# Cross-attention query operand: ordering of the GPSIMD half-copies and slot reuse of the QA ring

A Trainium2 kernel in raw Bass, reviewed for correctness before it was run.

## The reference

~~~python
import numpy as np
import jax
import jax.numpy as jnp
def _softmax(x, axis=-1):
    return jax.nn.softmax(x, axis=axis)
def _gelu(x):
    return jax.nn.gelu(x, approximate=True)
def _silu(x):
    return jax.nn.silu(x)
def _sigmoid(x):
    return jax.nn.sigmoid(x)
def _layernorm(x, axis=-1, eps=1e-05):
    m = jnp.mean(x, axis=axis, keepdims=True)
    v = jnp.var(x, axis=axis, keepdims=True)
    return (x - m) / jnp.sqrt(v + eps)
def _scatter_add(tgt, idx, src, axis=0):
    return tgt.at[idx].add(src)
def _segment_sum(src, seg, n):
    return jax.ops.segment_sum(src, seg, n)
kernel_name = 'mk_decoder_postln_d1_seqx_r8_7aa371'
def setup_inputs(seed: int=0):
    np.random.seed(seed)
    _w = jnp.asarray
    def _rec_inputs():
        import jax
        import jax.numpy as jnp
        _rk = jax.random.key(seed)
        x = -0.0002928 + 1 * jax.random.normal(jax.random.fold_in(_rk, 1), (2, 256, 256), jnp.float32)
        _lenS = 256 - jax.random.randint(jax.random.fold_in(_rk, 7), (2,), 0, max(1, 256 // 4) + 1, jnp.int32)
        _lenS2 = 512 - jax.random.randint(jax.random.fold_in(_rk, 8), (2,), 0, max(1, 512 // 4) + 1, jnp.int32)
        _ctx_512P = jax.random.normal(jax.random.fold_in(_rk, 11), (2, 16, 64), jnp.float32)
        _ctx_512c = jax.random.dirichlet(jax.random.fold_in(_rk, 511), 0.3 * jnp.ones((16,), jnp.float32), (2, 512))
        _ctx_512t = jnp.einsum('bsk,bkd->bsd', _ctx_512c, _ctx_512P)
        _ctx_512t = _ctx_512t * jax.lax.rsqrt(jnp.mean(jnp.square(_ctx_512t)) + 1e-12) * 0.953939
        ctx_512 = 0.000227908 + 0.99994 * (_ctx_512t + 0.3 * jax.random.normal(jax.random.fold_in(_rk, 611), (2, 512, 64), jnp.float32))
        return (x, ctx_512)
    x, ctx_512 = _rec_inputs()
    def _L0_attn_setup():
        import jax, jax.numpy as jnp
        import numpy as np
        import math
        H = 256
        NH = 16
        HD = H // NH
        LAT = 64
        B, S = (2, 256)
        ROPE_DIM = H // 4
        def _rope_cos_sin(seq_len, dim, base=10000.0):
            inv_freq = 1.0 / base ** (jnp.arange(0, dim, 2, dtype=jnp.float32) / dim)
            t = jnp.arange(seq_len, dtype=jnp.float32)
            freqs = jnp.outer(t, inv_freq)
            emb = jnp.concatenate([freqs, freqs], -1)
            return (jnp.cos(emb), jnp.sin(emb))
        def _apply_rotary(x, cos, sin):
            h = x.shape[-1] // 2
            x1, x2 = (x[..., :h], x[..., h:])
            return jnp.concatenate([x1 * cos - x2 * sin, x1 * sin + x2 * cos], -1)
        key = jax.random.key(seed)
        ks = jax.random.split(key, 8)
        def lin(k, out_d, in_d):
            k1, k2 = jax.random.split(k)
            return (jax.random.normal(k1, (out_d, in_d), jnp.float32) * 0.02, jax.random.normal(k2, (out_d,), jnp.float32) * 0.02)
        Wq_down, bq_down = lin(ks[0], LAT, H)
        Wkv_down, bkv_down = lin(ks[1], LAT, H)
        Wq_up, bq_up = lin(ks[2], H // 2, LAT)
        Wk_up, bk_up = lin(ks[3], H // 2, LAT)
        Wv_up, bv_up = lin(ks[4], H, LAT)
        Wo, bo = lin(ks[5], H, H)
        hidden_states = jax.random.normal(ks[6], (B, S, H), jnp.float32)
        return dict(hidden_states=hidden_states, Wq_down=Wq_down, bq_down=bq_down, Wkv_down=Wkv_down, bkv_down=bkv_down, Wq_up=Wq_up, bq_up=bq_up, Wk_up=Wk_up, bk_up=bk_up, Wv_up=Wv_up, bv_up=bv_up, Wo=Wo, bo=bo)
    _L0_attn_all = _L0_attn_setup()
    _L0_attn_in = {k: v for k, v in _L0_attn_all.items() if k in ('Wq_down', 'bq_down', 'Wkv_down', 'bkv_down', 'Wq_up', 'bq_up', 'Wk_up', 'bk_up', 'Wv_up', 'bv_up', 'Wo', 'bo')}
    del _L0_attn_all
    def _L0_xattn_setup():
        import jax, jax.numpy as jnp
        import numpy as np
        B, S, L = (2, 128, 128)
        DIM_Q, H, K, D_C, D_CQ, R = (256, 16, 128, 64, 192, 64)
        def _rope_tables(seq_len, dim, dtype):
            inv_freq = 1.0 / 10000.0 ** (jnp.arange(0, dim, 2, dtype=dtype) / dim)
            t = jnp.arange(seq_len, dtype=dtype)
            freqs = t[:, None] * inv_freq[None, :]
            sin = jnp.repeat(jnp.sin(freqs), 2, axis=-1)
            cos = jnp.repeat(jnp.cos(freqs), 2, axis=-1)
            return (sin, cos)
        def _rotate_half(x):
            h = x.shape[-1] // 2
            return jnp.concatenate([-x[..., h:], x[..., :h]], axis=-1)
        key = jax.random.key(seed)
        ks = jax.random.split(key, 8)
        s_in = 1.0 / np.sqrt(DIM_Q)
        s_k = 1.0 / np.sqrt(K)
        s_cq = 1.0 / np.sqrt(D_CQ)
        s_c = 1.0 / np.sqrt(D_C)
        return {'hidden_q': jax.random.normal(ks[0], (B, S, DIM_Q), jnp.float32), 'kv_c': jax.random.normal(ks[1], (B, L, D_C), jnp.float32), 'Wq': jax.random.normal(ks[2], (H * K, DIM_Q), jnp.float32) * s_in, 'w_kc_q': jax.random.normal(ks[3], (H, K, D_CQ), jnp.float32) * s_k, 'w_kc_kv': jax.random.normal(ks[4], (H, K, D_C), jnp.float32) * s_k, 'W_qr': jax.random.normal(ks[5], (H, D_CQ, R), jnp.float32) * s_cq / np.sqrt(R), 'W_kr': jax.random.normal(ks[6], (H, D_C, R), jnp.float32) * s_c, 'Wo': jax.random.normal(ks[7], (DIM_Q, H * K), jnp.float32) * s_k}
    _L0_xattn_all = _L0_xattn_setup()
    _L0_xattn_in = {k: v for k, v in _L0_xattn_all.items() if k in ('Wq', 'w_kc_q', 'w_kc_kv', 'W_qr', 'W_kr', 'Wo')}
    del _L0_xattn_all
    def _L0_ffn_setup():
        import jax, jax.numpy as jnp
        import numpy as np
        NUM_EXPERTS = 8
        TOP_K = 2
        ROUTE_SCALE = 1.0
        DIM = 256
        HIDDEN = 128
        BATCH, SEQ = (4, 64)
        def _moe(x, gate, expert_bias, w1, w2, w3, shared_w1, shared_w2, shared_w3):
            bs, slen, dim = x.shape
            xt = x.reshape(-1, dim)
            scores = jax.nn.sigmoid((xt @ gate.T).astype(jnp.float32))
            _, sel = jax.lax.top_k(scores + expert_bias[None, :], TOP_K)
            top_scores = jnp.take_along_axis(scores, sel, axis=1) * ROUTE_SCALE
            flat_sel = sel.reshape(-1)
            order = jnp.argsort(flat_sel, stable=True)
            scores_sorted = top_scores.reshape(-1)[order]
            token_idx = order // TOP_K
            expert_ids = flat_sel[order]
            routed = xt[token_idx]
            routed = (routed.astype(jnp.float32) * scores_sorted[:, None]).astype(x.dtype)
            xb = routed.astype(jnp.bfloat16)
            out_r = jnp.zeros_like(routed)
            for e in range(NUM_EXPERTS):
                w1e = w1[e].astype(jnp.bfloat16)
                w2e = w2[e].astype(jnp.bfloat16)
                w3e = w3[e].astype(jnp.bfloat16)
                h = jax.nn.silu(xb @ w1e.T) * (xb @ w3e.T)
                oe = (h @ w2e.T).astype(routed.dtype)
                out_r = out_r + jnp.where((expert_ids == e)[:, None], oe, 0.0)
            hs = jax.nn.silu(xt @ shared_w1.T) * (xt @ shared_w3.T)
            out = hs @ shared_w2.T
            out = out.at[token_idx].add(out_r)
            return out.reshape(bs, slen, dim)
        key = jax.random.key(seed)
        ks = jax.random.split(key, 9)
        s = 0.02
        return {'x': jax.random.normal(ks[0], (BATCH, SEQ, DIM), jnp.float32), 'gate': jax.random.normal(ks[1], (NUM_EXPERTS, DIM), jnp.float32) * s, 'expert_bias': jnp.zeros((NUM_EXPERTS,), jnp.float32), 'w1': jax.random.normal(ks[2], (NUM_EXPERTS, HIDDEN, DIM), jnp.float32) * s, 'w2': jax.random.normal(ks[3], (NUM_EXPERTS, DIM, HIDDEN), jnp.float32) * s, 'w3': jax.random.normal(ks[4], (NUM_EXPERTS, HIDDEN, DIM), jnp.float32) * s, 'shared_w1': jax.random.normal(ks[5], (HIDDEN, DIM), jnp.float32) * s, 'shared_w2': jax.random.normal(ks[6], (DIM, HIDDEN), jnp.float32) * s, 'shared_w3': jax.random.normal(ks[7], (HIDDEN, DIM), jnp.float32) * s}
    _L0_ffn_all = _L0_ffn_setup()
    _L0_ffn_in = {k: v for k, v in _L0_ffn_all.items() if k in ('gate', 'expert_bias', 'w1', 'w2', 'w3', 'shared_w1', 'shared_w2', 'shared_w3')}
    del _L0_ffn_all
    return {'x': x, 'ctx_512': ctx_512, 'L0_attn_Wq_down': _L0_attn_in['Wq_down'], 'L0_attn_bq_down': _L0_attn_in['bq_down'], 'L0_attn_Wkv_down': _L0_attn_in['Wkv_down'], 'L0_attn_bkv_down': _L0_attn_in['bkv_down'], 'L0_attn_Wq_up': _L0_attn_in['Wq_up'], 'L0_attn_bq_up': _L0_attn_in['bq_up'], 'L0_attn_Wk_up': _L0_attn_in['Wk_up'], 'L0_attn_bk_up': _L0_attn_in['bk_up'], 'L0_attn_Wv_up': _L0_attn_in['Wv_up'], 'L0_attn_bv_up': _L0_attn_in['bv_up'], 'L0_attn_Wo': _L0_attn_in['Wo'], 'L0_attn_bo': _L0_attn_in['bo'], 'L0_xattn_Wq': _L0_xattn_in['Wq'], 'L0_xattn_w_kc_q': _L0_xattn_in['w_kc_q'], 'L0_xattn_w_kc_kv': _L0_xattn_in['w_kc_kv'], 'L0_xattn_W_qr': _L0_xattn_in['W_qr'], 'L0_xattn_W_kr': _L0_xattn_in['W_kr'], 'L0_xattn_Wo': _L0_xattn_in['Wo'], 'L0_ffn_gate': _L0_ffn_in['gate'], 'L0_ffn_expert_bias': _L0_ffn_in['expert_bias'], 'L0_ffn_w1': _L0_ffn_in['w1'], 'L0_ffn_w2': _L0_ffn_in['w2'], 'L0_ffn_w3': _L0_ffn_in['w3'], 'L0_ffn_shared_w1': _L0_ffn_in['shared_w1'], 'L0_ffn_shared_w2': _L0_ffn_in['shared_w2'], 'L0_ffn_shared_w3': _L0_ffn_in['shared_w3']}
def reference(x, ctx_512, L0_attn_Wq_down, L0_attn_bq_down, L0_attn_Wkv_down, L0_attn_bkv_down, L0_attn_Wq_up, L0_attn_bq_up, L0_attn_Wk_up, L0_attn_bk_up, L0_attn_Wv_up, L0_attn_bv_up, L0_attn_Wo, L0_attn_bo, L0_xattn_Wq, L0_xattn_w_kc_q, L0_xattn_w_kc_kv, L0_xattn_W_qr, L0_xattn_W_kr, L0_xattn_Wo, L0_ffn_gate, L0_ffn_expert_bias, L0_ffn_w1, L0_ffn_w2, L0_ffn_w3, L0_ffn_shared_w1, L0_ffn_shared_w2, L0_ffn_shared_w3):
    import jax
    import jax.numpy as jnp
    def _L0_attn_ref(hidden_states, Wq_down, bq_down, Wkv_down, bkv_down, Wq_up, bq_up, Wk_up, bk_up, Wv_up, bv_up, Wo, bo):
        import jax, jax.numpy as jnp
        import numpy as np
        import math
        H = 256
        NH = 16
        HD = H // NH
        LAT = 64
        B, S = (2, 256)
        ROPE_DIM = H // 4
        def _rope_cos_sin(seq_len, dim, base=10000.0):
            inv_freq = 1.0 / base ** (jnp.arange(0, dim, 2, dtype=jnp.float32) / dim)
            t = jnp.arange(seq_len, dtype=jnp.float32)
            freqs = jnp.outer(t, inv_freq)
            emb = jnp.concatenate([freqs, freqs], -1)
            return (jnp.cos(emb), jnp.sin(emb))
        def _apply_rotary(x, cos, sin):
            h = x.shape[-1] // 2
            x1, x2 = (x[..., :h], x[..., h:])
            return jnp.concatenate([x1 * cos - x2 * sin, x1 * sin + x2 * cos], -1)
        bsz, seq, _ = hidden_states.shape
        q_lat = hidden_states @ Wq_down.T + bq_down
        kv_lat = hidden_states @ Wkv_down.T + bkv_down
        cos, sin = _rope_cos_sin(seq, ROPE_DIM)
        q_half = q_lat @ Wq_up.T + bq_up
        q = jnp.concatenate([q_half, _apply_rotary(q_half, cos, sin)], -1)
        k_half = kv_lat @ Wk_up.T + bk_up
        k = jnp.concatenate([k_half, _apply_rotary(k_half, cos, sin)], -1)
        v = kv_lat @ Wv_up.T + bv_up
        q = q.reshape(bsz, seq, NH, HD).transpose(0, 2, 1, 3)
        k = k.reshape(bsz, seq, NH, HD).transpose(0, 2, 1, 3)
        v = v.reshape(bsz, seq, NH, HD).transpose(0, 2, 1, 3)
        scores = jnp.einsum('bhqd,bhkd->bhqk', q, k) / math.sqrt(HD)
        attn = jax.nn.softmax(scores, axis=-1)
        out = jnp.einsum('bhqk,bhkd->bhqd', attn, v)
        out = out.transpose(0, 2, 1, 3).reshape(bsz, seq, H)
        return out @ Wo.T + bo
    def _L0_xattn_ref(hidden_q, kv_c, Wq, w_kc_q, w_kc_kv, W_qr, W_kr, Wo):
        import jax, jax.numpy as jnp
        import numpy as np
        B, S, L = (2, 128, 128)
        DIM_Q, H, K, D_C, D_CQ, R = (256, 16, 128, 64, 192, 64)
        def _rope_tables(seq_len, dim, dtype):
            inv_freq = 1.0 / 10000.0 ** (jnp.arange(0, dim, 2, dtype=dtype) / dim)
            t = jnp.arange(seq_len, dtype=dtype)
            freqs = t[:, None] * inv_freq[None, :]
            sin = jnp.repeat(jnp.sin(freqs), 2, axis=-1)
            cos = jnp.repeat(jnp.cos(freqs), 2, axis=-1)
            return (sin, cos)
        def _rotate_half(x):
            h = x.shape[-1] // 2
            return jnp.concatenate([-x[..., h:], x[..., :h]], axis=-1)
        b, s, _ = hidden_q.shape
        l = kv_c.shape[1]
        q_hk = (hidden_q @ Wq.T).reshape(b, s, H, K)
        q_big = jnp.einsum('bshk,hkq->bshq', q_hk, w_kc_q)
        sin, cos = _rope_tables(l, D_C, kv_c.dtype)
        kv_rope = kv_c * cos[None] + _rotate_half(kv_c) * sin[None]
        q_r = jnp.einsum('bshq,hqr->bhsr', q_big, W_qr)
        k_r = jnp.einsum('bld,hdr->bhlr', kv_rope, W_kr)
        scores = jnp.einsum('bhsr,bhlr->bhsl', q_r, k_r)
        attn = jax.nn.softmax(scores, axis=-1)
        ctx_c = jnp.einsum('bhsl,bld->bhsd', attn, kv_rope)
        ctx_lat = jnp.einsum('bhsd,hkd->bshk', ctx_c, w_kc_kv)
        out = ctx_lat.reshape(b, s, H * K) @ Wo.T
        return out
    def _L0_ffn_ref(x, gate, expert_bias, w1, w2, w3, shared_w1, shared_w2, shared_w3):
        import jax, jax.numpy as jnp
        import numpy as np
        NUM_EXPERTS = 8
        TOP_K = 2
        ROUTE_SCALE = 1.0
        DIM = 256
        HIDDEN = 128
        BATCH, SEQ = (4, 64)
        def _moe(x, gate, expert_bias, w1, w2, w3, shared_w1, shared_w2, shared_w3):
            bs, slen, dim = x.shape
            xt = x.reshape(-1, dim)
            scores = jax.nn.sigmoid((xt @ gate.T).astype(jnp.float32))
            _, sel = jax.lax.top_k(scores + expert_bias[None, :], TOP_K)
            top_scores = jnp.take_along_axis(scores, sel, axis=1) * ROUTE_SCALE
            flat_sel = sel.reshape(-1)
            order = jnp.argsort(flat_sel, stable=True)
            scores_sorted = top_scores.reshape(-1)[order]
            token_idx = order // TOP_K
            expert_ids = flat_sel[order]
            routed = xt[token_idx]
            routed = (routed.astype(jnp.float32) * scores_sorted[:, None]).astype(x.dtype)
            xb = routed.astype(jnp.bfloat16)
            out_r = jnp.zeros_like(routed)
            for e in range(NUM_EXPERTS):
                w1e = w1[e].astype(jnp.bfloat16)
                w2e = w2[e].astype(jnp.bfloat16)
                w3e = w3[e].astype(jnp.bfloat16)
                h = jax.nn.silu(xb @ w1e.T) * (xb @ w3e.T)
                oe = (h @ w2e.T).astype(routed.dtype)
                out_r = out_r + jnp.where((expert_ids == e)[:, None], oe, 0.0)
            hs = jax.nn.silu(xt @ shared_w1.T) * (xt @ shared_w3.T)
            out = hs @ shared_w2.T
            out = out.at[token_idx].add(out_r)
            return out.reshape(bs, slen, dim)
        return _moe(x, gate, expert_bias, w1, w2, w3, shared_w1, shared_w2, shared_w3)
    x = _layernorm(x + _L0_attn_ref(x, L0_attn_Wq_down, L0_attn_bq_down, L0_attn_Wkv_down, L0_attn_bkv_down, L0_attn_Wq_up, L0_attn_bq_up, L0_attn_Wk_up, L0_attn_bk_up, L0_attn_Wv_up, L0_attn_bv_up, L0_attn_Wo, L0_attn_bo), axis=-1)
    x = _layernorm(x + _L0_xattn_ref(x, ctx_512, L0_xattn_Wq, L0_xattn_w_kc_q, L0_xattn_w_kc_kv, L0_xattn_W_qr, L0_xattn_W_kr, L0_xattn_Wo), axis=-1)
    x = _layernorm(x + _L0_ffn_ref(x, L0_ffn_gate, L0_ffn_expert_bias, L0_ffn_w1, L0_ffn_w2, L0_ffn_w3, L0_ffn_shared_w1, L0_ffn_shared_w2, L0_ffn_shared_w3), axis=-1)
    return x
_drawn_inputs = setup_inputs
def setup_inputs(seed=0):
    import zlib
    import numpy as np
    out = dict(_drawn_inputs(seed))
    spreads = {'L0_ffn_expert_bias': (0.0, 0.8)}
    factors = {'L0_attn_Wq_down': 8.0,
     'L0_attn_bq_down': 8.0,
     'L0_attn_Wkv_down': 8.0,
     'L0_attn_bkv_down': 8.0,
     'L0_attn_Wq_up': 8.0,
     'L0_attn_bq_up': 8.0,
     'L0_attn_Wk_up': 8.0,
     'L0_attn_bk_up': 8.0,
     'L0_attn_Wv_up': 8.0,
     'L0_attn_bv_up': 8.0,
     'L0_attn_Wo': 8.0,
     'L0_attn_bo': 18.75,
     'L0_ffn_gate': 8.0,
     'L0_ffn_w1': 8.0,
     'L0_ffn_w2': 8.0,
     'L0_ffn_w3': 8.0,
     'L0_ffn_shared_w1': 5.152,
     'L0_ffn_shared_w2': 5.145,
     'L0_ffn_shared_w3': 5.128}
    for name, (base, spread) in spreads.items():
        noise = np.random.default_rng([zlib.crc32(name.encode()), seed]).standard_normal(out[name].shape)
        drawn = base * np.exp(spread * noise) if base else spread * noise
        out[name] = jnp.asarray(drawn.astype(out[name].dtype))
    for name, factor in factors.items():
        out[name] = (out[name] * factor).astype(out[name].dtype)
    return out
~~~

## The kernel before

This version failed with a data race:

~~~text
RaceCondition: Serialization hazard (Pool instruction with Q7 core 0 writing SBUF partitions 64-79 then Pool instruction with Q7 core 4 writing SBUF partitions 64-79): the earlier instruction is Pool instruction #47 and engine Pool is only synchronized with Pool instructions through #46 when the current instruction issues; two Q7 cores both reading, or both writing, the same 16 SBUF partitions at the same time can corrupt data and hang the Pool engine (seen on trn2 hardware). Make the Pool engine wait for the earlier instruction's completion before it issues the current one.
Earlier instruction:
I-168 :  PL TensorCopy wait:S[qhi_sb]>=3 out=[dt.float32r@QA_set+164352:[[2560, 64], [1, 256]]] in=[dt.float32@QA_set+512:[[2560, 64], [1, 256]]]  update:S[qdup_sb]++1
Current instruction:
I-171 :  PL Memset out=[dt.float32@pick_f_set:[[8, 128], [1, 8]]] mode=Const constant=0  update:S[pick_set]++1
~~~

Parts that the change does not touch are left out, as marked.

~~~python
from contextlib import ExitStack
import concourse.bass as bass
from concourse import mybir
F32 = mybir.dt.float32
F32R = mybir.dt.float32r
BF16 = mybir.dt.bfloat16
ACT = mybir.ActivationFunctionType
ALU = mybir.AluOpType
AX = mybir.AxisListType
P = 128
D = 256
T = 512
NT = T // P
SEQ = 256
NH = 16
HD = 16
NQUAD = NH // 4
NPAIR = NH // 2
LK = 512
DC = 64
NKC = LK // P
NE = 8
EPS = 1e-5
KROWS = 3 * HD
NUNIT = 2 * NPAIR
NGRP = 2 * NQUAD
ALAG = 2
PK = 776
LATE_STACKS = [(0, 3), (1, 0), (1, 1), (1, 2)]
# ... lines 30 to 38 left out
PRODUCTS = product_slots()
SH = 792
LAG = 2
NQ = 2 * LAG + 1
JOBS = ([(0, -1)] + [(0, e) for e in range(4)] + [(1, -1)] + [(0, e) for e in range(4, NE)]
        + [(1, e) for e in range(NE)])
LAST0 = 9
def decoder_layer(nc, xT_in, pk_in, rope_in, spread_in, wE_in, wcT_in, wq_in, bv_up, xn_in, bo, wop_in, wu_in, sh_in,
                  kv_in, w13_in, w2_in, out):
    stack = ExitStack()
    with stack:
        def sb(name, shape, dt=F32, scope=stack):
            return scope.enter_context(nc.sbuf_tensor(name, shape, dt))
        def sem(name):
            return stack.enter_context(nc.semaphore(name))
# ... lines 54 to 59 left out
        cx.close()
        probs = sb("probs", [P, 2, NKC, 512])
        ident = sb("ident", [P, P])
        ones64 = sb("ones64", [P, DC])
# ... lines 64 to 71 left out
        U_sb = sb("U_sb", [P, NPAIR, D])
        kv_dup = sb("kv_dup", [P, 2 * NKC, 2, DC])
        KA = sb("KA", [P, 2 * LK], F32R)
        KB = sb("KB", [DC + 4, 2 * LK], F32R)
# ... lines 76 to 99 left out
        CT = sb("CT", [P, NQUAD, T], scope=early)
        CN = sb("CN", [P, NQUAD, T], scope=early)
# ... lines 102 to 113 left out
        QS = sb("QS", [P, NPAIR, T], F32R, scope=early)
        KS = sb("KS", [P, NPAIR, T], F32R, scope=early)
# ... lines 116 to 118 left out
        kv_scope = ExitStack()
        kvp = sb("kvp", [P, 2 * NKC + NKC + NKC, DC], scope=kv_scope)
        kv_tmp = sb("kv_tmp", [P, 2 * NKC, DC], scope=kv_scope)
        kv_scope.close()
        wu = sb("wu", [P, NH, D + DC], scope=early)
# ... lines 124 to 146 left out
        QA = sb("QA", [P, NQ, 2, SEQ], F32R, scope=late)
        QB = sb("QB", [DC + 4, NQ, 2, SEQ], F32R, scope=late)
# ... lines 149 to 154 left out
        ps = stack.enter_context(nc.psum_tensor("ps", [P, 8, 512], F32))
# ... lines 156 to 227 left out
        qlo_sb = sem("qlo_sb")
        qdup_sb = sem("qdup_sb")
        qzero = sem("qzero")
        xmax_ps = sem("xmax_ps")
# ... lines 232 to 235 left out
        xm_sb = sem("xm_sb")
        xexp_ps = sem("xexp_ps")
        xexp_sb = sem("xexp_sb")
        xadd_sb = sem("xadd_sb")
# ... lines 240 to 257 left out
        hid_sb = sem("hid_sb")
        down_done = sem("down_done")
        stored = sem("stored")
        block = stack.enter_context(nc.Block())
        @block.sync
        def _(sp):
            sp.dma_start(xT[:], xT_in).then_inc(ld_x, 16)
            sp.dma_start(pk[:], pk_in).then_inc(ld_pk, 16)
            sp.dma_start(spread_f[:], spread_in).then_inc(ld_spread, 16)
            sp.dma_start(rope[:], rope_in).then_inc(ld_rope, 16)
            def product_weights(g):
                pairs, hs = slice(2 * g, 2 * g + 2), slice(4 * g, 4 * g + 4)
                sp.dma_start(wE[:, pairs, :], wE_in[:, pairs, :]).then_inc(ld_wg[g], 16)
                sp.dma_start(wcT[:, hs], wcT_in[:, hs]).then_inc(ld_wg[g], 16)
                sp.dma_start(wq[:, hs, :], wq_in[:, hs, :]).then_inc(ld_wg[g], 16)
            product_weights(0)
            sp.dma_start(bv_row[:], bv_up.rearrange("(a n) -> a n", a=1).broadcast_to([P, D])).then_inc(ld_bv, 16)
            product_weights(1)
            product_weights(2)
            product_weights(3)
            sp.dma_start(x_nat[:], xn_in).then_inc(ld_xn, 16)
            sp.dma_start(bo_row[:], bo.rearrange("(a n) -> a n", a=1).broadcast_to([P, D])).then_inc(ld_bo, 16)
            sp.dma_start(WoPT[:], wop_in).then_inc(ld_wop, 16)
            sp.wait_ge(kv_rot, 10)
            for g in range(4):
                hs = slice(4 * g, 4 * g + 4)
                sp.dma_start(wu[:, hs, :], wu_in[:, hs, :]).then_inc(ld_wu[g], 16)
            sp.dma_start(sh[:], sh_in).then_inc(ld_sh, 16)
            out_rows = out.rearrange("b (u p) d -> p (b u) d", p=P)
            for t in range(NT):
                sp.wait_ge(norm_sb[2], t + 1)
                sp.dma_start(out_rows[:, t, :], y[:, t, :]).then_inc(stored, 16)
            sp.wait_ge(stored, 16 * NT)
        @block.gpsimd
        def _(pool):
            g = nc.gpsimd
            pool.dma_start(kvp[:], kv_in).then_inc(ld_kv, 16)
            g.memset(ident[:], 0.0).then_inc(consts, 1)
            pool.wait_ge(consts, 1)
            g.affine_select(out=ident[:], in_=ident[:], pattern=[[-1, P]], compare_op=ALU.not_equal, fill=1.0,
                            base=0, channel_multiplier=1).then_inc(consts, 1)
            g.memset(ones64[:], 1.0).then_inc(consts, 1)
            g.memset(eps_col[:], EPS).then_inc(consts, 1)
            g.memset(mhalf[:], -0.5).then_inc(consts, 1)
            g.memset(own_rows[:], 1.0).then_inc(mask_set, 1)
            pool.wait_ge(mask_set, 1)
            g.affine_select(out=own_rows[:], in_=own_rows[:], pattern=[[-2, 2]], compare_op=ALU.is_ge, fill=0.0,
                            base=0, channel_multiplier=1).then_inc(mask_set, 1)
            pool.wait_ge(mask_set, 2)
            g.affine_select(out=own_rows[:], in_=own_rows[:], pattern=[[2, 2]], compare_op=ALU.is_ge, fill=0.0,
                            base=1, channel_multiplier=-1).then_inc(mask_set, 1)
            g.memset(mpad[:], 0.0).then_inc(mpad_zero, 1)
            g.memset(V1[:], 0.0).then_inc(v_init, 1)
            pool.wait_ge(v_init, 1)
            g.memset(V1[:, :, :, HD:HD + 1], 1.0).then_inc(v_init, 1)
            pool.wait_ge(ld_spread, 16)
            g.tensor_copy(spread[:].rearrange("p a b c -> p (a b c)"), spread_f[:]).then_inc(spread_sb, 1)
            pool.wait_ge(ld_rope, 16)
            for kq in range(2):
                pool.wait_ge(half_sb, kq + 1)
                g.tensor_tensor(rtmp[:, kq, 1, :].rearrange("p (b t) -> p b t", b=2), dense[:, kq, 0, :].rearrange("p (b t) -> p b t", b=2),
                                rope[:, 0:1, :].broadcast_to([P, 2, SEQ]), ALU.mult).then_inc(rot_cos, 1)
            for kq in range(2):
                pool.wait_ge(rot_sin, kq + 1)
                pool.wait_ge(rot_cos, kq + 1)
                g.tensor_tensor(dense[:, kq, 1, :], rtmp[:, kq, 0, :], rtmp[:, kq, 1, :], ALU.add).then_inc(rot_sb, 1)
            pool.wait_ge(ld_kv, 16)
            for b in range(2):
                bs = slice(NKC * b, NKC * b + NKC)
                H = DC // 2
                g.tensor_tensor(kv_tmp[:, bs, 0:H], kv_raw[:, bs, H:DC], kvs_sb[:, :, 0:H], ALU.mult).then_inc(kv_rot, 1)
                g.tensor_tensor(kv_tmp[:, bs, H:DC], kv_raw[:, bs, 0:H], kvs_sb[:, :, H:DC], ALU.mult).then_inc(kv_rot, 1)
                g.tensor_tensor(kv_dup[:, bs, 0, :], kv_raw[:, bs, :], kvc_sb[:], ALU.mult).then_inc(kv_rot, 1)
                pool.wait_ge(kv_rot, 5 * b + 3)
                g.tensor_tensor(kv_dup[:, bs, 0, :], kv_dup[:, bs, 0, :], kv_tmp[:, bs, :], ALU.add).then_inc(kv_rot, 1)
                pool.wait_ge(kv_rot, 5 * b + 4)
                g.tensor_copy(kv_dup[:, bs, 1, :], kv_dup[:, bs, 0, :]).then_inc(kv_rot, 1)
            g.memset(sel[:], 0.0).then_inc(consts, 1)
            pool.wait_ge(consts, 6)
            g.affine_select(out=sel[:].rearrange("p (g r) -> p g r", g=4), in_=sel[:].rearrange("p (g r) -> p g r", g=4),
                            pattern=[[-32, 4], [0, 32]], compare_op=ALU.not_equal, fill=1.0,
                            base=-HD, channel_multiplier=1).then_inc(consts, 1)
            pool.wait_ge(ld_bo, 16)
            pool.wait_ge(ld_xn, 16)
            for t in range(NT):
                g.tensor_tensor(x_nat[:, t, :], x_nat[:, t, :], bo_row[:], ALU.add).then_inc(xbo, 1)
            def reciprocal_root(k, t):
                pool.wait_ge(mv_sb[k], t + 1)
                g.tensor_tensor(rstd[:, k, t, 0:1], mv[:, k, t, 1:2], eps_col[:], ALU.add).then_inc(ve_sb[k], 1)
                pool.wait_ge(ve_sb[k], t + 1)
                g.tensor_tensor(rstd[:, k, t, 1:2], rstd[:, k, t, 0:1], mhalf[:], ALU.pow).then_inc(rstd_sb[k], 1)
            pool.wait_ge(consts, 7)
            for t in range(2):
                reciprocal_root(0, t)
            pool.wait_ge(M_out, NPAIR)
            pool.wait_ge(U_out, NPAIR // 2)
            def blank_maxima(n):
                pool.wait_ge(q_ps, n + 1)
                g.memset(QB[DC:DC + 4, n % NQ, :, :].bitcast(F32), 0.0).then_inc(qzero, 1)
                pool.wait_ge(qzero, n + 1)
            def other_half(n):
                for hh in range(2):
                    h, o = slice(DC * hh, DC * hh + DC), slice(DC * (1 - hh), DC * (1 - hh) + DC)
                    pool.wait_ge(qhi_sb, 2 * n + hh + 1)
                    g.tensor_copy(QA[o, n % NQ, hh, :], QA[h, n % NQ, hh, :].bitcast(F32)).then_inc(qdup_sb, 1)
            blank_maxima(0)
            other_half(0)
            blank_maxima(1)
            other_half(1)
            g.memset(pick_f[:], 0.0).then_inc(pick_set, 1)
            for part in range(2):
                pool.wait_ge(pick_set, part + 1)
                g.affine_select(out=pick_f[:], in_=pick_f[:], pattern=[[-1, NE]], compare_op=ALU.not_equal, fill=1.0,
                                base=-NE * part, channel_multiplier=1).then_inc(pick_set, 1)
            pool.wait_ge(pick_set, 3)
            g.tensor_copy(pick[:], pick_f[:].unsqueeze(2).broadcast_to([P, NE, P])).then_inc(pick_set, 1)
            g.memset(gate_rows[:].bitcast(F32), 0.0).then_inc(pick_set, 1)
            pool.wait_ge(exp_sb, 4 * NGRP)
            pool.dma_start(w13T[:], w13_in).then_inc(ld_moe, 16)
            pool.dma_start(w2T[:], w2_in).then_inc(ld_moe, 16)
            g.memset(before[:], 1.0).then_inc(const2, 1)
            pool.wait_ge(const2, 1)
            g.affine_select(out=before[:], in_=before[:], pattern=[[1, NE], [-1, NE]], compare_op=ALU.is_gt, fill=0.0,
                            base=0, channel_multiplier=0).then_inc(const2, 1)
            for n in range(NUNIT + LAG - 1):
                m = n - LAG
                if m >= 0:
                    s = m % 2
                    pool.wait_ge(xexp_sb, NKC * m + 2)
                    if m >= 2:
                        pool.wait_ge(xsum_done, m - 1)
                    g.tensor_tensor(psums[:, s, :], probs[:, s, 0, :], probs[:, s, 1, :], ALU.add).then_inc(xadd_sb, 1)
                    for kc in range(2, NKC):
                        pool.wait_ge(xexp_sb, NKC * m + kc + 1)
                        pool.wait_ge(xadd_sb, 3 * m + kc - 1)
                        g.tensor_tensor(psums[:, s, :], psums[:, s, :], probs[:, s, kc, :], ALU.add).then_inc(xadd_sb, 1)
                if n + 2 < NUNIT:
                    if m >= 0:
                        pool.wait_ge(xadd_sb, 3 * m + 3)
                    else:
                        pool.wait_ge(const2, 2)
                    blank_maxima(n + 2)
                    other_half(n + 2)
                if n in (3, 4):
                    reciprocal_root(0, n - 1)
                if n == NPAIR + LAG + 3:
                    reciprocal_root(1, 0)
                if n == NPAIR + LAG + 4:
                    reciprocal_root(1, 1)
            reciprocal_root(1, 2)
            reciprocal_root(1, 3)
            def scaled(k):
                pool.wait_ge(gates_sb, k // 2 + 1)
                e = 4 * (k // 2) + 2 + k % 2
                g.tensor_tensor(xe[:, 1, e], x2T[:, :, SEQ:2 * SEQ], gates[:, k, :].unsqueeze(1).broadcast_to([P, 2, SEQ]),
                                ALU.mult).then_inc(xe_pool, 1)
            scaled(0)
            scaled(1)
            scaled(2)
            scaled(3)
            for t in range(NT):
                reciprocal_root(2, t)
        def up_bank(q):
            return 4 + q % 3
        def gates_bank(b, v):
            return (7, 6)[v % 2] if b == 0 else (7, 1)[v % 2]
        def xe_ready(b, e):
            if b == 0:
                return xe_dve, e + 1
            k = 2 * (e // 4) + e % 2 + 1
            return (xe_pool, k) if e // 2 % 2 else (xe_dve, NE + k)
        def query_bank(n):
            return 5 if n == 1 else 6
        @block.tensor
        def _(pe):
            def bank(k):
                return ps[:, k, :]
            def keep_busy(count, k):
                for _ in range(count):
                    pe.matmul(ps[:, k, 0:2 * P], busy[:, 0:P], busy[:], start=True, stop=True)
            def keep_warm(count):
                ones = ident[:].bitcast(BF16)
                for _ in range(count):
                    pe.matmul(ps[:, 7, 0:2 * P], ones[:, 0:P], ones, start=True, stop=True)
            pe.wait_ge(busy_set, 1)
            keep_busy(20, 0)
            pe.wait_ge(ld_x, 16)
            pe.wait_ge(ld_pk, 16)
            for c in range(2):
                mm = pe.matmul(bank(4), WdT[:, c, :], xT[:, c, :], start=(c == 0), stop=(c == 1))
            mm.then_inc(lat_ps, 1)
            keep_busy(6, 0)
            pe.wait_ge(lat_sb, 1)
            for swap in range(2):
                for kq in range(2):
                    rows = slice(DC * kq, DC * kq + DC)
                    pe.matmul(bank(4 + 2 * kq + swap), WuT[rows, swap, :], lat[rows, :], start=True, stop=True).then_inc(up_ps, 1)
            def values(t0):
                if t0 == 0:
                    pe.wait_ge(half_sb, 1)
                else:
                    pe.wait_ge(v_sb, 1)
                for k in range(2):
                    t = t0 + k
                    mm = pe.matmul(ps[:, 4, k * D:k * D + D], lat[0:DC, t * P:(t + 1) * P], WvT, start=True, stop=True)
                mm.then_inc(v_ps, 1)
            def stack_tiles(n, qs, first_bank):
                half, kq = n // 2, n % 2
                pe.wait_ge(hi_sb, n + 1)
                pe.wait_ge(lo_sb, n + 1)
                for part, src in enumerate([dhi, dlo]):
# ... lines 469 to 529 left out
            def attn_pv(i):
# ... lines 531 to 537 left out
                for kc in range(2):
                    for hh in range(4):
                        mm = pe.matmul(ps[32 * hh:32 * hh + 32, 4, 0:SEQ], V1[:, 2 * b + kc, 4 * g + hh, :],
                                       probs[:, i % 2, hh, kc * SEQ:(kc + 1) * SEQ], start=(kc == 0), stop=(kc == 1),
                                       tile_position=(0, 32 * hh))
                mm.then_inc(pv_done, 1)
            def attn_sum(i):
# ... lines 545 to 562 left out
            def context_T(b):
# ... lines 564 to 567 left out
                else:
                    pe.wait_ge(kvT_sb, 2)
                    pe.wait_ge(kvT_lo, 1)
                for j in range(NKC):
                    mm = pe.transpose(ps[:, 4, j * P:(j + 1) * P],
                                      kv_dup[:, NKC * b + j, :, :].rearrange("p s d -> p (s d)"), ident[:])
                mm.then_inc(kvT_ps, 1)
            def step_E(p):
# ... lines 576 to 683 left out
            def xmax(n, r):
                b = n // NPAIR
                hh, qt = r // 2, r % 2
                u = 4 * n + r
                s = n % NQ
                if r == 0:
                    pe.wait_ge(qzero, n + 1)
                    pe.wait_ge(qdup_sb, 2 * n + 2)
                    pe.wait_ge(qlo_sb, 2 * n + 2)
                if u >= 2:
                    pe.wait_ge(xmax_sb, u - 1)
                q = slice(qt * P, qt * P + P)
                o = bank(u % 2)
                pe.matmul(o, QA[:, s, hh, q], KA[:, b * LK:(b + 1) * LK], start=True, stop=False)
                pe.matmul(o, QB[:, s, hh, q], KB[:, b * LK:(b + 1) * LK],
                          start=False, stop=True).then_inc(xmax_ps, 1)
            def xmaxT(n):
# ... lines 701 to 708 left out
            def xexp(n, kc):
                b = n // NPAIR
                u = NKC * n + kc
                s = n % NQ
                if kc == 0:
                    pe.wait_ge(xm_sb, 2 * n + 2)
# ... lines 715 to 720 left out
                pe.matmul(o, KA[:, k0:k0 + P], QA[:, s, :, :], start=True, stop=False)
                pe.matmul(o, KB[:, k0:k0 + P], QB[:, s, :, :], start=False, stop=True).then_inc(xexp_ps, 1)
            def xsum(n):
                if n == NUNIT - 1:
                    pe.wait_ge(xlast_sb, NKC - 1)
                else:
                    pe.wait_ge(xadd_sb, 3 * n + 3)
                for hh in range(2):
                    mm = pe.matmul(ps[DC * hh:DC * hh + DC, 4 + n % 2, SEQ:2 * SEQ], ones64[:],
                                   psums[:, n % 2, hh * SEQ:(hh + 1) * SEQ], start=True, stop=True)
                mm.then_inc(xsum_done, 1)
            def xpv(n, kc):
                b = n // NPAIR
                pe.wait_ge(xexp_sb, NKC * n + kc + 1)
                if kc == 0 and n < 2:
                    pe.wait_ge(sums_sb, NGRP)
                if kc == 0 and n >= 2:
                    pe.wait_ge(ctxn_sb, n - 1)
                for hh in range(2):
                    mm = pe.matmul(ps[DC * hh:DC * hh + DC, 4 + n % 2, 0:SEQ], kv_dup[:, NKC * b + kc, 0, :],
                                   probs[:, n % 2, kc, hh * SEQ:(hh + 1) * SEQ], start=(kc == 0), stop=(kc == NKC - 1))
                if kc == NKC - 1:
                    mm.then_inc(xpv_done, 1)
            def out_proj(t, p):
# ... lines 745 to 826 left out
            for n in range(NUNIT + LAG):
# ... lines 828 to 886 left out
                if n >= LAG + 1:
                    for kc in range(NKC):
                        xpv(n - LAG - 1, kc)
                    xsum(n - LAG - 1)
            spread_gates(0, 3)
            for kc in range(NKC):
                xpv(NUNIT - 1, kc)
            xsum(NUNIT - 1)
            out_proj(2, 6)
            out_proj(3, 6)
            up(0)
            pe.wait_ge(xexp_sb, NKC * NUNIT)
            base_rows(0, 0)
            out_proj(2, 7)
# ... lines 901 to 932 left out
        def _(act):
            a = nc.scalar
            act.wait_ge(lat_ps, 1)
            a.activation(lat[:], ps[:, 4, :], ACT.Identity, bias=bias_d).then_inc(lat_sb, 1)
            for kq in range(2):
                act.wait_ge(up_ps, kq + 1)
                a.activation(dhi[:, kq, 0, :], ps[:, 4 + 2 * kq, :], ACT.Identity,
                             bias=bias_u[:, 2 * kq:2 * kq + 1]).then_inc(hi_sb, 1)
            def half_out(kq):
                act.wait_ge(lo_sb, kq + 1)
                a.activation(dense[:, kq, 0, :], ps[:, 4 + 2 * kq, :], ACT.Identity,
                             bias=bias_u[:, 2 * kq:2 * kq + 1]).then_inc(half_sb, 1)
            def stack_out(kq, count, pairs, first_bank):
                act.wait_ge(stack_ps, count)
                src = ps[:, first_bank:first_bank + 2, :]
                if kq == 0:
                    a.activation(KS[:, pairs, :], src, ACT.Identity, bias=one_rows).then_inc(stack_act, 1)
                else:
                    a.activation(QS[:, pairs, :], src, ACT.Copy).then_inc(stack_act, 1)
            def rotated_hi(kq):
                act.wait_ge(rot_sb, kq + 1)
                a.activation(dhi[:, kq, 1, :], dense[:, kq, 1, :], ACT.Copy).then_inc(hi_sb, 1)
            half_out(0)
            stack_out(0, 1, slice(0, 2), 0)
            half_out(1)
            stack_out(1, 2, slice(0, 2), 0)
            def attn_exp(i, pr):
                n = 2 * i + pr
                act.wait_ge(exp_ps, n + 1)
                if pr == 0 and i >= 2:
                    act.wait_ge(pv_done, i - 1)
                for par in range(2):
                    a.activation(probs[:, i % 2, 2 * pr + par, :], ps[:, 2 + par, :], ACT.Exp, scale=0.25).then_inc(exp_sb, 1)
            def attn_sums_out(i):
                act.wait_ge(sum_ps, i + 1)
                if i >= 1:
                    act.wait_ge(rcp_sb, i)
                a.activation(sums[:], ps[:, 4, SEQ:2 * SEQ], ACT.Copy).then_inc(sums_sb, 1)
            def step_E(p):
                act.wait_ge(E_ps, p + 1)
                if p >= 2:
                    act.wait_ge(G_ps, p - 1)
                a.activation(E_sb[:, p % 2].rearrange("p a b -> p (a b)"), ps[0:96, 5, 0:2 * P], ACT.Copy).then_inc(E_out, 1)
            def step_G(p):
                act.wait_ge(G_ps, p + 1)
                if p >= 2:
                    act.wait_ge(M_ps, p - 1)
                a.activation(G_sb[:, p % 2, :], ps[:, 6, 0:P], ACT.Copy).then_inc(G_out, 1)
            def step_M(p):
                act.wait_ge(M_ps, p + 1)
                a.activation(M_sb[:, :, p, :], ps[:, 7, 0:D].rearrange("p (c m) -> p c m", c=2), ACT.Copy).then_inc(M_out, 1)
            def step_U(v, o):
                act.wait_ge(U_ps, v + 1)
                a.activation(U_sb[:, 2 * v:2 * v + 2, :].rearrange("p a b -> p (a b)"), o, ACT.Copy).then_inc(U_out, 1)
            def context_T(b):
                ks = slice(b * LK, (b + 1) * LK)
                act.wait_ge(kvT_ps, b + 1)
                a.activation(KA[:, ks], ps[:, 4, :], ACT.Copy).then_inc(kvT_sb, 1)
                if b == 0:
                    act.wait_ge(ones_ready, 1)
                act.wait_ge(kvT_sb, 2 * b + 1)
                a.activation(KB[0:DC, ks], KA[0:DC, ks].bitcast(F32), ACT.Copy).then_inc(kvT_sb, 1)
            def attn_ct(i):
                b, g = i // NQUAD, i % NQUAD
                act.wait_ge(pv_done, i + 1)
                a.activation(CT[:, g, b * SEQ:(b + 1) * SEQ], ps[:, 4, 0:SEQ], ACT.Copy).then_inc(ct_sb, 1)
            def normed_T(k, dst, t, bank_no):
                act.wait_ge(nT_ps[k], t + 1)
                a.activation(dst[:, :, t * P:(t + 1) * P], ps[:, bank_no, 0:D].rearrange("p (c q) -> p c q", c=2),
                             ACT.Copy).then_inc(nT_sb[k], 1)
            step_E(0)
            step_E(1)
            step_G(0)
            for i in range(NGRP + 1):
                for j in range(4):
                    if i == 0 and j in (1, 2):
                        rotated_hi(j - 1)
                    if (i, j) == LATE_STACKS[0]:
                        stack_out(0, 3, slice(4, 6), 2)
                    if (i, j) == LATE_STACKS[2]:
                        stack_out(1, 5, slice(4, 6), 2)
                    if i >= ALAG and j % 2 == 0:
                        attn_exp(i - ALAG, j // 2)
                    if i >= ALAG + 2 and j == 0:
                        attn_sums_out(i - ALAG - 2)
                    if i >= ALAG + 1 and j == 2:
                        attn_ct(i - ALAG - 1)
                    if i in (2, 3) and j == 1:
                        context_T(i - 2)
                    for step, p in PRODUCTS.get((i, j), []):
                        if step == "E":
                            step_E(p)
                        elif step == "M":
                            step_M(p)
                        else:
                            step_G(p)
                    if i == 6 and j == 1:
                        step_U(0, ps[:, 5, :])
                    if i == 7 and j == 1:
                        step_U(1, ps[:, 5, :])
                    if i == 8 and j < 2:
                        step_U(2 + j, ps[:, j, :])
                    if i == 8 and j >= 2:
                        normed_T(0, x1T, j - 2, 8 - j)
            def query_hi(n):
                act.wait_ge(q_ps, n + 1)
                if n >= NQ:
                    act.wait_ge(xexp_ps, NKC * (n - NQ) + NKC)
                for hh in range(2):
                    h = slice(DC * hh, DC * hh + DC)
                    a.activation(QA[h, n % NQ, hh, :], ps[h, query_bank(n), 0:SEQ], ACT.Copy).then_inc(qhi_sb, 1)
            def xexp(n, kc):
                u = NKC * n + kc
                act.wait_ge(xexp_ps, u + 1)
                if kc == 0 and n >= 2:
                    act.wait_ge(xpv_done, n - 1)
                    act.wait_ge(xadd_sb, 3 * n - 3)
                a.activation(probs[:, n % 2, kc, :], ps[:, 2 + u % 2, :], ACT.Exp).then_inc(xexp_sb, 1)
            def gate_exp(b, o):
                act.wait_ge(gate_ps, b + 1)
                a.activation(gexp[:, 2 * b:2 * b + 2].rearrange("p a b -> p (a b)"), o[:, 0:2 * NE], ACT.Tanh,
                             scale=0.5).then_inc(gexp_sb, 1)
            def gates_T(b, o):
                act.wait_ge(rows_ps, b + 1)
                if b == 0:
                    act.wait_ge(pick_set, 5)
                a.activation(gate_rows[0:2 * NE, b, :], o[0:2 * NE, 0:SEQ], ACT.Copy).then_inc(rows_sb, 1)
            def gates_out(v):
                act.wait_ge(gates_ps, 6 if v == 1 else 7)
                a.activation(gates[:, v - 1:v + 1, :].rearrange("p k q -> p (k q)"), ps[:, gates_bank(1, v), :],
                             ACT.Copy).then_inc(gates_sb, 1)
            def silu(q):
                act.wait_ge(up_done, q + 1)
                if q >= 3:
                    act.wait_ge(hid_sb, q - 2)
                a.activation(sil[:, q % 3, :], ps[:, up_bank(q), 0:SEQ], ACT.Silu).then_inc(sil_sb, 1)
            def maxima_rows(n):
                act.wait_ge(xmT_ps, n + 1)
                for hh in range(2):
                    a.activation(QB[DC:DC + 4, n % NQ, hh, :], ps[0:4, 6, 0:SEQ], ACT.Copy,
                                 scale=own_rows[0:4, hh:hh + 1]).then_inc(xm_sb, 1)
            act.wait_ge(mask_set, 3)
            query_hi(0)
            query_hi(1)
            for n in range(NUNIT + LAG + 1):
                for r in range(4):
                    if LAG <= n < NUNIT + LAG:
                        xexp(n - LAG, r)
                    if n == 0 and r % 2 == 0:
                        attn_exp(NGRP - 1, r // 2)
                    if n < 3 and r == 0:
                        attn_sums_out(NGRP - 3 + n)
                    if n < 2 and r == 2:
                        attn_ct(NGRP - 2 + n)
                    if n == 5 and r in (1, 3):
                        normed_T(0, x1T, 2 + r // 2, 7)
                    if r == 1 and 1 <= n <= NUNIT:
                        maxima_rows(n - 1)
                    if r == 3 and n + 2 < NUNIT:
                        query_hi(n + 2)
                    if n == NE + 6 and r == 3:
                        normed_T(1, x2T, 0, 7)
                    if n == NE + 7 and r == 1:
                        normed_T(1, x2T, 1, 7)
                    if n == NE + 7 and r == 3:
                        gate_exp(0, ps[:, 7, 0:SEQ])
                    if n == NUNIT and r == 2:
                        gates_T(0, ps[:, 7, 0:SEQ])
            for q in range(4):
                silu(q)
            normed_T(1, x2T, 2, 0)
            normed_T(1, x2T, 3, 1)
            silu(4)
            gate_exp(1, ps[:, 0, :])
            silu(5)
            silu(6)
            gates_T(1, ps[:, 0, :])
            silu(7)
            gates_out(1)
            for q in range(8, len(JOBS)):
                silu(q)
                if q == 9:
                    gates_out(3)
        @block.vector
        def _(dve):
            v = nc.vector
            v.memset(busy[:], 1.0).then_inc(busy_set, 1)
            v.memset(KB[:].bitcast(F32), 1.0).then_inc(ones_ready, 1)
            dve.wait_ge(ld_pk, 16)
            def half_lo(kq):
                dve.wait_ge(hi_sb, kq + 1)
                v.scalar_tensor_tensor(out=dlo[:, kq, 0, :], in0=ps[:, 4 + 2 * kq, :], scalar=bias_u[:, 2 * kq:2 * kq + 1],
                                       in1=dhi[:, kq, 0, :].bitcast(F32), op0=ALU.add, op1=ALU.subtract).then_inc(lo_sb, 1)
            def sine(kq):
                if kq == 0:
                    dve.wait_ge(ld_rope, 16)
                dve.wait_ge(up_ps, 2 + kq + 1)
                v.scalar_tensor_tensor(out=rtmp[:, kq, 0, :].rearrange("p (b t) -> p b t", b=2),
                                       in0=ps[:, 5 + 2 * kq, :].rearrange("p (b t) -> p b t", b=2),
                                       scalar=bias_u[:, 2 * kq + 1:2 * kq + 2],
                                       in1=rope[:, 1:2, :].broadcast_to([P, 2, SEQ]), op0=ALU.add, op1=ALU.mult).then_inc(rot_sin, 1)
            def rotated_lo(kq):
                dve.wait_ge(hi_sb, 2 + kq + 1)
                v.tensor_tensor(dlo[:, kq, 1, :], dense[:, kq, 1, :], dhi[:, kq, 1, :].bitcast(F32),
                                ALU.subtract).then_inc(lo_sb, 1)
            def stack_out(kq, count, pairs):
                dve.wait_ge(stack_ps, count)
                if kq == 0:
                    v.tensor_scalar(KS[:, pairs, :], ps[:, 2:4, :], one_rows, None, ALU.add).then_inc(stack_dve, 1)
                else:
                    v.tensor_copy(QS[:, pairs, :], ps[:, 2:4, :]).then_inc(stack_dve, 1)
            def values(tt):
                dve.wait_ge(v_ps, tt + 1)
# ... lines 1146 to 1236 left out
            def query_lo(n):
                for hh in range(2):
                    dve.wait_ge(qhi_sb, 2 * n + 2)
                    h = slice(DC * hh, DC * hh + DC)
                    v.tensor_tensor(QB[0:DC, n % NQ, hh, :], ps[h, query_bank(n), 0:SEQ], QA[h, n % NQ, hh, :].bitcast(F32),
                                    ALU.subtract).then_inc(qlo_sb, 1)
            def xmax(n, r):
                u = 4 * n + r
                hh, qt = r // 2, r % 2
                dve.wait_ge(xmax_ps, u + 1)
                v.tensor_reduce(xmneg[:, n % 4, qt, hh:hh + 1], ps[:, u % 2, :], AX.X, ALU.max,
                                negate=True).then_inc(xmax_sb, 1)
            def xmax_split(n):
# ... lines 1250 to 1302 left out
            for n in range(NUNIT + LAG + 2):
# ... lines 1304 to 1335 left out
                if n == NUNIT + 1:
                    for kc in range(1, NKC):
                        dve.wait_ge(xexp_sb, NKC * (NUNIT - 1) + kc + 1)
                        if kc == 1:
                            dve.wait_ge(xsum_done, NUNIT - 2)
# ... lines 1341 to 1386 left out
def rotary_tables():
# ... lines 1388 to 1392 left out
    rope_c = np.tile(cos.T, (4, 1))
    rope_s = np.concatenate([np.tile(-sin.T, (2, 1)), np.tile(sin.T, (2, 1))], 0)
# ... lines 1395 to 1397 left out
    sin = np.concatenate([-sin[:, :DC // 2], sin[:, DC // 2:]], 1)
    rows = lambda a: a.reshape(NKC, P, DC).transpose(1, 0, 2)
    return np.stack([rope_c, rope_s], 1), rows(cos), rows(sin)
def spread_table():
# ... lines 1402 to 1411 left out
def laid_out(i):
# ... lines 1413 to 1449 left out
    w2 = f('L0_ffn_w2').transpose(2, 0, 1)
    kv = np.concatenate([rows(f('ctx_512').reshape(2 * LK, DC), 2 * NKC), kv_c, kv_s], 1)
    return dict(xT=rows(x.T, 2), pk=pk, rope=rope, spread=spread_table(), wE=wE, wcT=wcT, wq=wq, bv=f('L0_attn_bv_up'),
                xn=rows(x, NT), bo=f('L0_attn_bo'), wop=wop.reshape(P, NQUAD, D), wu=wu, sh=sh, kv=kv, w13=w13, w2=w2)
def kernel(**inputs):
# ... lines 1455 to 1459 left out
    for name, a in laid_out(inputs).items():
        a = np.ascontiguousarray(a)
        arrays[f"in_{name}"] = a
        args.append(nc.dram_tensor(f"in_{name}", a.shape, mybir.dt.from_np(a.dtype), kind="ExternalInput").ap())
    args.append(nc.dram_tensor("out_0", (2, SEQ, D), F32, kind="ExternalOutput").ap())
# ... lines 1465 to 1468 left out
~~~

## The change

Each cross-attention unit needs its rounded query in both partition halves of `QA`: ScalarE writes one half from PSUM and GPSIMD copies it to the other. The change makes GPSIMD wait for each half-copy's own completion before it issues anything else, so that cores writing partitions outside their own block never overlap a later Pool instruction. It also drops ScalarE's explicit wait on `xexp_ps` before a `QA` slot is reused, since the exponentials that ScalarE runs earlier in the same loop already wait for a later count of that semaphore.

~~~diff
--- before.py
+++ after.py
@@ -359,8 +359,9 @@
                 for hh in range(2):
                     h, o = slice(DC * hh, DC * hh + DC), slice(DC * (1 - hh), DC * (1 - hh) + DC)
                     pool.wait_ge(qhi_sb, 2 * n + hh + 1)
                     g.tensor_copy(QA[o, n % NQ, hh, :], QA[h, n % NQ, hh, :].bitcast(F32)).then_inc(qdup_sb, 1)
+                    pool.wait_ge(qdup_sb, 2 * n + hh + 1)
             blank_maxima(0)
             other_half(0)
             blank_maxima(1)
             other_half(1)
@@ -1035,10 +1036,8 @@
                     if i == 8 and j >= 2:
                         normed_T(0, x1T, j - 2, 8 - j)
             def query_hi(n):
                 act.wait_ge(q_ps, n + 1)
-                if n >= NQ:
-                    act.wait_ge(xexp_ps, NKC * (n - NQ) + NKC)
                 for hh in range(2):
                     h = slice(DC * hh, DC * hh + DC)
                     a.activation(QA[h, n % NQ, hh, :], ps[h, query_bank(n), 0:SEQ], ACT.Copy).then_inc(qhi_sb, 1)
             def xexp(n, kc):
~~~

## The check

The check is the build for the chip, then a run in the instruction-level simulator with its race detector on. The run must end, and the outputs must be finite and agree with the reference within bounds. The ways it can end:

A. it passes
B. a data race: two accesses to the same memory (SBUF, PSUM or DRAM) that nothing orders, a PSUM bank conflict among them
C. a semaphore race: a wait that different increments can meet, or an increment or clear that is not ordered with a wait and can change what the wait sees
D. deadlock or hang: instructions wait on each other for ever, whether the build finds the cycle, the simulator stops, or the run times out
E. NaN or inf turns up in an output or on the way
F. wrong values: finite, but they differ from the reference by more than the check allows
G. a read of memory that was never written or still holds another tile's data, or an access out of bounds
H. the build refuses the kernel: no space, an operand or instruction that the hardware rules do not allow, or a check of the builder such as low-precision accumulation
I. the chip stops the program with an error

## The review, before the run

**Slot reuse of `QA` without the removed wait (highest risk).** `QA` has `NQ = 5` slots, so `query_hi(n)` overwrites the slot of unit n-5. The last TensorE readers of that slot are the `xexp(n-5, kc)` matmuls. The removed line waited for `xexp_ps >= 4(n-5)+4 = 4n-16`.

ScalarE calls `query_hi(n)` at loop trip n-2, `r == 3`. In that same `r`, the body first runs `xexp(n - LAG, r)`, which is unit n-4, kc 3. It waits for `xexp_ps >= u + 1 = 4(n-4)+4 = 4n-12`, four counts beyond the removed wait.

The guard `LAG <= n < NUNIT + LAG` holds on every trip concerned: units 5..15 run at trips 3..13. For unit 5, the trip-3 wait is 8 and the old wait was 4. For unit 15, the trip-13 wait is 48 and the old one was 44. The removed wait was redundant on every trip.

**Other users of the old slot.**
- Pool's read and write in `other_half(n-5)` are covered because `xmax(n-5, 0)` waits `qdup_sb >= 2(n-5)+2` before the `xexp(n-5)` matmuls.
- VectorE's read in `query_lo(n-5)` is covered by the `qlo_sb` wait in the same place.
- Pool's new write to the opposite half waits `qhi_sb >= 2n+hh+1`, so it inherits ScalarE's ordering. `query_lo(n)` does so through `qhi_sb >= 2n+2`.

**`QB` rows 64..67.** `blank_maxima(N)` runs at Pool trip N-2, after `xadd_sb >= 3(N-4)+3` when N >= 4. Those sums need all of unit N-4's exponentials. TensorE has therefore passed unit N-5, the previous user of the slot. Safe.

**The Pool hazard.** In the `hh = 0` copy, core 0 reads partitions 0-15 and writes 64-79; `hh = 1` is the mirror. The GPSIMD reference in the Trainium skill says that consecutive Pool instructions are no barrier between cores. `pool.wait_ge(qdup_sb, 2 * n + hh + 1)` now follows each copy, inside the `hh` loop. The copy reported (unit 1, `hh = 0`) is therefore complete before the second copy and before the `pick_f` memset.

In the other direction, each pair of copies follows `pool.wait_ge(qzero, n + 1)` on the immediately preceding Pool memset. Every core has then finished its earlier Pool work. The later `psums`, `scaled` and `reciprocal_root` operations keep input and output on matching partitions.

**Counts of `qdup_sb`.** There are two increments per unit and 16 units (0 and 1 before the loop, 2..15 inside), 32 in all. The new wait asks for exactly the copy just issued, and no later copy can be in flight to meet it. TensorE's last wait is 2·15+2 = 32.

**Deadlock.** The new wait depends only on a Pool copy already issued, whose input wait was met beforehand. Pool trip n needs unit n-2's exponentials. Those need maxima of unit n-2, whose half-copies Pool issued at trip n-4 or before the loop. No cycle appears. ScalarE loses a wait and gains none.

**Layout and numerics.** The copies still give `QA` the same high part in both halves, matching `KA`. `QB` still holds the residual and the maxima rows. No dtype, shape or PSUM bank changes. VectorE's `query_lo` has only one SBUF tensor input, so the quadrant rule for two SBUF inputs does not arise.

**Least trust.** The earlier run stopped at the `pick_f` memset, so it gives no evidence that the later cross-attention and expert code passes. Parts of the TensorE and VectorE loops are not visible. Among the changed lines, slot reuse deserves the least trust because it now relies on call order inside the ScalarE loop, but the arithmetic closes it.

Chances: A 82%, B 8%, C 2%, D 2%, E 1%, F 3%, G 1%, H 1%, I 0%.

Forecast: A.

## The result

The version passed the check. It also gave the right result on a Trainium2 chip.

## Why

**The reported hazard.** The message of the earlier run names as its earlier instruction `I-168`, a Pool copy waiting for `S[qhi_sb]>=3`. In `other_half`, `2 * n + hh + 1` is 3 for n = 1, hh = 0. The offsets agree: a `QA` row is 5·2·256 = 2560 elements, so unit 1 starts at column 512. The output 164352 is 64·2560 + 512, which is partition 64 at that column.

The message has core 0 writing partitions 64-79 and, in the `pick_f` memset, core 4 writing them too. Pool was synchronized only through #46, and the copy was #47.

**What orders it now.** Each copy is followed by `pool.wait_ge(qdup_sb, 2 * n + hh + 1)`. Only these copies raise `qdup_sb` in the Pool code, by one each, and Pool waits after every one. The value can therefore be reached only when the copy just issued has completed. For unit 1 the waits are for 3 and 4, and both come before `g.memset(pick_f[:], 0.0)`.

The same holds inside the loop. Without the wait, on most trips the next Pool instruction after the copies would be the `psums` addition of the next trip, and its waits on `xexp_sb` and `xsum_done` concern earlier units. A value one lower, `2 * n + hh`, would be met by the previous copy: the wait after the hh = 1 copy would then cover the hh = 0 copy, but leave the hh = 1 copy itself unordered with the memset (not run).

**The removed wait.** ScalarE's `query_hi(n)` overwrites the slot of unit n-5. The old line asked for `xexp_ps` at 4(n-5)+4 = 4n-16. `query_hi(n + 2)` is called at `r == 3`, after `xexp(n - LAG, r)` in the same pass. So unit n is written after ScalarE has waited for the kc = 3 product of unit n-4, which is 4(n-4)+4 = 4n-12.

For unit 5 that is 8 against 4, and for unit 15 it is 48 against 44. Units 0 to 4 take fresh slots. With `NQ` at 3 the slot's last reader would be unit n-3 and the count owed 4n-8, more than ScalarE has waited for (not run).

**Other users of the old slot.** `xmax(n, 0)` waits for `qdup_sb` and `qlo_sb` at `2 * n + 2`. Pool's copies and VectorE's residual for a unit are thus finished before TensorE reads that unit, and so before the exponential products that ScalarE waits on.

`blank_maxima` clears rows 64 to 67 of `QB` for unit N only after `xadd_sb >= 3(N-4)+3` when N >= 4. That needs all exponentials of unit N-4, which lie behind TensorE's reads of unit N-5.

**No deadlock.** In code order the copy comes first and the new wait after it, so the new wait is for work that Pool has already issued. ScalarE only loses a wait.

**What is not settled.** The two edits were run together, so no run separates them. A single wait after both copies of a unit might have been enough: the two copies have no 16-partition group that two cores both read or both write. That was not run. The message also does not show why unit 0's copies, followed by a memset at partitions 64 to 67, drew no earlier report. The pass shows that the remaining TensorE and VectorE code works with this change, without showing the margin there.

## On a chip

The result states that the kernel also gave the right result on a Trainium2 chip, but a correct run there does not by itself show that two Q7 cores can never overlap on the same partitions. That rests on the completion wait in the code, on the tool message, which says the overlap can corrupt data and hang the Pool engine, and on the "GPSIMD Engine Reference" page of the Trainium skill, by which consecutive Pool instructions are no barrier between cores.

## The review in hindsight

The forecast was right. The deciding step was working out the removed wait in numbers: "It waits for `xexp_ps >= u + 1 = 4(n-4)+4 = 4n-12`, four counts beyond the removed wait." The review then checked the guard `LAG <= n < NUNIT + LAG` over trips 3 to 13, so the replacement was shown to exist on every trip where a slot is used again.

On the Pool side it placed the new wait inside the `hh` loop and noted that no later copy could meet it. It also followed the slot's other users, Pool and VectorE, through the `qdup_sb` and `qlo_sb` waits at the head of `xmax`, and gave `QB` its own argument through `xadd_sb`.

It rightly said that the earlier run stopped at the `pick_f` memset and proved nothing about later code. No real flaw appears in the steps that carry the forecast.

## What to carry to other kernels

When a Pool instruction writes partitions that belong to another Q7 core, wait for its completion before a later Pool instruction in which a different core writes the same 16 partitions, even one on an unrelated tensor; the clash reported here was with a memset of `pick_f`. Make the wait's value name the copy just issued. Check the other direction too: here the wait on `qzero` before each pair of copies shows that the earlier Pool work is finished.
When a change drops a wait as redundant, find the wait on the same semaphore and engine that comes earlier in program order, check that it runs on every trip where a slot is used again, and compare the two counts on those trips.
